# A change to a kernel

A Trainium2 kernel in raw Bass. Each change is traced through the code before it is run; then its result is given, and at the end why.

## The inputs

The reference program's inputs, by name, type and shape:

~~~text
L0_attn_hidden_states: float32 [16, 256, 128]
L0_attn_Wq: float32 [128, 1024]
L0_attn_Wkv: float32 [128, 2048]
L0_attn_Wo: float32 [1024, 128]
L0_attn_bo: float32 [128]
L0_ffn_signatures_raw: float32 [64, 128]
L0_ffn_knot_values: float32 [8]
L0_ffn_temperature: float32 [1]
L0_ffn_compress_w1: float32 [128, 32]
L0_ffn_compress_b1: float32 [32]
L0_ffn_compress_w2: float32 [32, 2]
L0_ffn_compress_b2: float32 [2]
L0_ffn_spline_w1: float32 [64, 2, 16]
L0_ffn_spline_b1: float32 [64, 16]
L0_ffn_spline_w2: float32 [64, 16, 1]
L0_ffn_spline_b2: float32 [64, 1]
L0_ffn_directions: float32 [64, 128]
L0_ffn_norm_gamma: float32 [128]
L0_ffn_norm_beta: float32 [128]
L0_ffn_output_scale: float32 [1]
L1_attn_wq_lin: float32 [128, 128]
L1_attn_bq_lin: float32 [128]
L1_attn_wk_lin: float32 [128, 128]
L1_attn_bk_lin: float32 [128]
L1_attn_wv_lin: float32 [128, 128]
L1_attn_bv_lin: float32 [128]
L1_attn_wq_loc: float32 [128, 128]
L1_attn_bq_loc: float32 [128]
L1_attn_wk_loc: float32 [128, 128]
L1_attn_bk_loc: float32 [128]
L1_attn_wv_loc: float32 [128, 128]
L1_attn_bv_loc: float32 [128]
L1_attn_wo: float32 [128, 128]
L1_attn_bo: float32 [128]
L1_attn_wg1: float32 [384, 128]
L1_attn_bg1: float32 [128]
L1_attn_wg2: float32 [128, 128]
L1_attn_bg2: float32 [128]
L1_attn_rel_bias: float32 [129, 16]
L1_attn_ln_g: float32 [128]
L1_attn_ln_b: float32 [128]
L1_ffn_ln_g: float32 [128]
L1_ffn_ln_b: float32 [128]
L1_ffn_Wq: float32 [128, 1024]
L1_ffn_Wk: float32 [128, 1024]
L1_ffn_Wv: float32 [128, 1024]
L1_ffn_q_scale: float32 [16, 1, 64]
L1_ffn_k_scale: float32 [16, 1, 64]
L1_ffn_Wo: float32 [1024, 128]
L1_ffn_gate_w: float32 [128, 8]
L1_ffn_gate_b: float32 [8]
L1_ffn_w1: float32 [8, 128, 512]
L1_ffn_b1: float32 [8, 512]
L1_ffn_w2: float32 [8, 512, 128]
L1_ffn_b2: float32 [8, 128]
~~~

## The kernel

This version passes the check below. Parts that the changes do not touch are left out, as marked.

~~~python
import concourse.bass as bass
from concourse import mybir
from contextlib import ExitStack
F32 = mybir.dt.float32
BF16 = mybir.dt.bfloat16
ALU = mybir.AluOpType
ACT = mybir.ActivationFunctionType
AX = mybir.AxisListType.X
NB, S, D = 16, 256, 128
P = 128
NT = S // P
NP = 2
TT = NP * NT
TOK = NP * S
NH, DH = 16, 64
NC = NH * DH // P
CL, TPC, KN = 8, 8, 8
TILES = CL * TPC
GRID, COMP = 16, 32
WH, WD = 16, 8
QT = 64
HALF = 32
KEY0 = [0, 32, 96, 128]
NE, FF = 8, 512
FC = FF // P
EPS = 1e-5
NEG = -1e30
CAUSAL_FILL = -1e9
TBL = 2 * GRID + GRID + GRID + 1 + D
COLS = {}
ROWS = {}
def _place(table, names):
    at = 0
    for name, n in names:
        table[name] = (at, n)
        at += n
    return at
N_COLS = _place(COLS, [("l1_g", 1), ("l1_b", 1), ("bq_lin", 1), ("bq_loc", 1), ("bk_loc", 1), ("bv_loc", 1),
                       ("bg1", 1), ("bg2", 1), ("f_g", 1), ("f_b", 1), ("cb1", 1), ("oscale", 1), ("temp", 1),
                       ("qs", NC), ("ks", NC), ("b1", NE * FC), ("headmask", WH)])
N_ROWS = _place(ROWS, [("bo0", D), ("gamma", D), ("beta", D), ("bk_lin", D), ("bv_lin", D), ("bo1", D),
                       ("f_g", D), ("f_b", D), ("gate_b", NE), ("knots", KN), ("jlo", KN - 1), ("jhi", KN - 1),
                       ("first", 8)])
def merged(*programs):
    live = [[next(g, None), g] for g in programs]
    while live := [x for x in live if x[0] is not None]:
        first = min(live, key=lambda x: x[0])
        first[0] = next(first[1], None)
def whole_net(nc, d):
    ctx = ExitStack()
    with ctx:
        def sb(name, shape, dt=F32):
            return ctx.enter_context(nc.sbuf_tensor(name, shape, dt))
        def sem(name):
            return ctx.enter_context(nc.semaphore(name))
        cols = sb("cols", [P, N_COLS])
        rows = sb("rows", [P, N_ROWS])
        ident = sb("ident", [P, P])
        ident_bf = sb("ident_bf", [P, P], BF16)
        causal = sb("causal", [P, P], BF16)
        A = sb("A", [P, NH, P])
# ... lines 62 to 67 left out
        w1a = sb("w1a", [P, 6, D])
# ... lines 69 to 71 left out
        bias_t = sb("bias_t", [P, 2, WH, P])
# ... lines 73 to 75 left out
        WB = 3
# ... lines 77 to 87 left out
        GQ = sb("GQ", [P, NH, S])
        OT0 = GQ[:, :, :].rearrange("p (c a) n -> p c a n", a=2)[:, :, 0, :]
        ETw = sb("ETw", [P, WH, P])
# ... lines 91 to 94 left out
        Sw = E0[:, :, :, :].rearrange("p a t (g n) -> p a (t g) n", n=P)
# ... lines 96 to 98 left out
        linT, winT = qlinT, q_e
# ... lines 100 to 109 left out
        hT = sb("hT", [P, TOK])
# ... lines 111 to 128 left out
        def part(n):
            used[0] += n
            return spare[:, used[0] - n:used[0]]
# ... lines 132 to 139 left out
        hh = part(TT * GRID).rearrange("p (t n) -> p t n", t=TT)
        vlin1 = sb("vlin1", [P, TT, 2, D])
        kv = sb("kv", [P, NP, 2, D])
        qloc = sb("qloc", [P, TOK])
        kloc = sb("kloc", [P, TOK])
        hidg, gt = qloc, kloc
        VM = sb("VM", [P, 2, WH * (P + WD)])
        nmw = sb("nmw", [P, 3, 4])
        rsw = sb("rsw", [P, 3, 4])
        xh = sb("xh", [P, TT, D])
        xn2 = sb("xn2", [P, TT, D])
        yo = xn2
        h2T = sb("h2T", [P, TOK])
        QK = sb("QK", [P, 2, NC, S])
        hid = QK[:, :, :, :].rearrange("p a (f b) n -> p a f (b n)", f=FC)
# ... lines 155 to 177 left out
        ps = ctx.enter_context(nc.psum_tensor("ps", [P, 8, 512], F32))
        bank1 = [ps[:, n, :] for n in range(4)]
        bank2 = [ps[:, 4 + n, :] for n in range(4)]
        def col(name, n=0, w=1):
            at = COLS[name][0] + n
            return cols[:, at:at + w]
        def row(name):
            at, n = ROWS[name]
            return rows[:, at:at + n]
        def row_t(name):
            at, n = ROWS[name]
            return rows[:, at:at + n].unsqueeze(1).broadcast_to((P, TT, n))
        def tri(ap, a):
            return ap.rearrange("p (a n) -> p a n", a=a)
        w_first = sem("w_first")
# ... lines 193 to 205 left out
        with nc.Block(no_gpsimd_drain=True) as block:
            @block.sync
            def _(sp):
                for dst, src in first_loads:
                    sp.dma_start(dst, src).then_inc(w_first, 16)
                for dst, src in second_loads:
                    sp.dma_start(dst, src).then_inc(w_second, 16)
            @block.gpsimd
            def _(pool):
                for n, (ap, value) in enumerate(((half_neg[:, :], -0.5), (vlin1[:, :, 1, :], 1.0), (gel[COMP:COMP + 1, :], 1.0),
                                                 (causal[:, :], 0.0), (VM[:, :, :], 0.0))):
                    nc.gpsimd.memset(ap, value).then_inc(setup_pool, 1)
                    pool.wait_ge(setup_pool, n + 1)
                nc.gpsimd.affine_select(out=causal[:, :], in_=causal[:, :], compare_op=ALU.is_ge, fill=CAUSAL_FILL,
                                        base=0, pattern=[[-1, P]], channel_multiplier=1)
            @block.vector
            def _(dve):
                n = [0]
                def link(ins):
                    n[0] += 1
                    ins.then_inc(setup_dve, 1)
                    dve.wait_ge(setup_dve, n[0])
                dve.wait_ge(w_first, 16 * len(first_loads))
                nc.vector.tensor_copy(ident_bf[:, :], ident[:, :])
                nc.vector.tensor_scalar(neg_bg2[:, :], col("bg2"), -1.0, None, ALU.mult)
                link(nc.vector.tensor_scalar(inv_t[:, :], col("temp"), 1e-6, None, ALU.add))
                link(nc.vector.reciprocal(inv_t[:, :], inv_t[:, :]))
                link(nc.vector.tensor_tensor(kqs[:, :], col("qs", 0, NC), col("ks", 0, NC), ALU.mult))
                link(nc.vector.tensor_scalar(kqs[:, :], kqs[:, :], 10.0, None, ALU.mult))
                k = row("knots")
                nc.vector.tensor_copy(knot_tab[:, 0, :], k[:, 0:KN - 1])
                nc.vector.tensor_tensor(knot_tab[:, 1, :], k[:, 1:KN], k[:, 0:KN - 1], ALU.subtract)
                nc.vector.tensor_copy(knot_tab[:, 2, :], row("jlo"))
                dve.wait_ge(a_ready, 4)
                sig = router[:, CL:CL + TILES]
                q, low = raw[:, 0:TILES], raw[:, TILES:2 * TILES]
                nc.vector.tensor_scalar(q, sig, 0.3, None, ALU.is_gt)
                link(nc.vector.tensor_scalar(low, sig, -0.3, None, ALU.is_lt))
                link(nc.vector.tensor_tensor(q, q, low, ALU.subtract))
                link(nc.vector.tensor_tensor(q, q, sig, ALU.subtract))
                link(nc.vector.tensor_tensor(sig, sig, q, ALU.add))
                by = sig.rearrange("p (c t) -> p t c", c=CL)
                total, neg = raw[:, 128:128 + CL], raw[:, 136:136 + CL]
                link(nc.vector.tensor_tensor(total, by[:, 0, :], by[:, 1, :], ALU.add))
                for t in range(2, TPC):
                    link(nc.vector.tensor_tensor(total, total, by[:, t, :], ALU.add))
                nc.vector.tensor_scalar(neg, total, 0.0, None, ALU.is_lt)
                link(nc.vector.tensor_scalar(total, total, 0.0, None, ALU.is_gt))
                link(nc.vector.tensor_tensor(router[:, 0:CL], total, neg, ALU.subtract))
            @block.tensor
            def _(pe):
                pe.wait_ge(w_first, 16 * len(first_loads))
                for u in range(4):
                    for h in range(4 * u, 4 * u + 4):
                        last = nc.tensor.matmul(bank1[u][:, (h % 4) * P:(h % 4 + 1) * P], wqT[:, h, :], wkT[:, h, :],
                                                start=True, stop=True)
                    last.then_inc(a_ready, 1)
            @block.scalar
            def _(act):
                for u in range(4):
                    act.wait_ge(a_ready, u + 1)
                    nc.scalar.activation(A[:, 4 * u:4 * u + 4, :], tri(bank1[u], 4), ACT.Copy).then_inc(a_copied, 1)
                act.wait_ge(a_copied, 4)
        names = """
            x_next x_taken
            proj0 proj0_act proj0_dve sc0 max0 exp0 ri0_ready norm0 tr0 et0_act et0_dve av0 ot0_act wo0_done y1_ready
            xb_ready dve1 ve1_ready rstd1_ready x1b_ready
            x1_ready x1tr x1T_ready route_ready gelu_ready compress_ready comp_ready sc_copied exp_c sel_ready exp_l
            hot_ready hot_tr hotT_ready got_ready x2_ready x2b_ready xn_ready xn_tr hT_ready
            lin_qk lin_v q_exp k_exp klin_raw qlin_ready klin_ready vlin_ready kv_done kv_copied lin_done lin_ready linT_ready
            loc_q loc_k qloc_ready kloc_ready qm_ready vm_ready vm_proj
            w_sc w_add w_max w_exp w_sum w_norm w_tr w_et w_av winT_ready
            g1_done g1_ready g2_done g_exp mixed o1_done x3_ready
            x3_taken dve2 dve2q acc_ready ve2_ready rstd2_ready xn2_ready tr2 hT2_ready
            v2_proj v2_copied qk_proj sq_ready ss_ready rn_ready qn_ready qk_tr q_copied k_copied
            sc2 max2 exp2 ri2_ready norm2 tr2e et2_act et2_dve av2 ot2_done wo2_done
            o2_ready o2_tr o2T_ready gate_done gl_ready gexp_done gate_ready gate_tr gateT_ready
            hid_done hid_ready out_done out_used y_ready y_stored w_e0 w_e1 w_e2
# ... lines 284 to 287 left out
        class Chain:
            def __init__(self, eng, name):
                self.eng, self.sem, self.n, self.key, self.step = eng, s[name], 0, 0.0, 0.0
            def at(self, key, until=None, steps=0):
                self.key, self.step = key, (until - key) / (steps + 1) if steps else 0.0
                return key
            def __call__(self, ins):
                self.n += 1
                ins.then_inc(self.sem, 1)
                self.key += self.step
                yield self.key
                self.eng.wait_ge(self.sem, self.n)
        K = dict(p0=0, p1=78, h0=12, h0d=3.2, w=190, wd=2.6, wb=24, g=246, v=4, v1=68, q=4, qd=2.1, h2=23, h2d=2.2,
                 o=130, e=138, ed=8, z=215)
        KN_W = 3.5
        def kp(b, u):
            return K[f"p{b}"] + 0.9 * u
        def k0(b, h):
            return K[f"p{b}"] + K["h0"] + K["h0d"] * h
        def kw(b, u):
            return K["w"] + K["wb"] * b + K["wd"] * u
        def kf(x):
            return k0(1, NH + 3) + 1 + (kw(0, 0) - k0(1, NH + 3) - 1) * x
        def second_at(b):
            return K["v1"] if b else K["v"]
        def kv2(b, u):
            return second_at(b) + u
        def kq(b, u):
            return second_at(b) + K["q"] + K["qd"] * u
        def k2(b, h):
            return second_at(b) + K["h2"] + K["h2d"] * h
        def kx(e):
            return K["e"] + K["ed"] * e
        NORM = {1: [k0(1, NH + 3) + 0.5, kf(0.66), kf(0.74), kf(0.81), K["g"] + 7],
                2: [0.1, K["o"] + 0.05, K["z"], K["z"] + KN_W + 2]}
        def first_sync(sp, next_pair):
            yield k0(1, NH)
            sp.wait_ge(s["sc0"], NP * NH)
            sp.wait_ge(s["xb_ready"], 1)
            sp.wait_ge(s["proj0"], NP * 12)
            sp.dma_start(xT[:, :, :], d["xT"][bass.ds(next_pair, 1), :, :, :].rearrange("a p t n -> (a p) t n"))\
                .then_inc(s["x_next"], 16)
            sp.dma_start(xr[:, :, :], d["xr"][bass.ds(next_pair, 1), :, :, :].rearrange("a p t n -> (a p) t n"))\
                .then_inc(s["x_next"], 16)
            yield 1000
            sp.wait_ge(s["x_next"], 32)
        def proj_bank(u):
            return bank1[u % 3]
        def first_pe(pe):
# ... lines 337 to 426 left out
            last.then_inc(s["lin_v"], 1)
            nc.tensor.matmul(bank1[1][:, :], w1a[:, 4, :], hT[:, :], start=True, stop=True).then_inc(s["loc_k"], 1)
            pe.wait_ge(s["vlin_ready"], 1)
            nc.tensor.matmul(bank1[0][:, :], w1a[:, 3, :], hT[:, :], start=True, stop=True).then_inc(s["loc_q"], 1)
            yield kf(0.94)
            pe.wait_ge(s["klin_ready"], 1)
# ... lines 433 to 439 left out
            pe.wait_ge(s["kv_copied"], 1)
            for j in range(2):
                for b in range(NP):
                    last = nc.tensor.matmul(bank1[3 - j][:, b * S:(b + 1) * S], kv[:, b, j, :], qlinT[:, b * S:(b + 1) * S],
                                            start=True, stop=True)
            last.then_inc(s["lin_done"], 1)
            pe.wait_ge(s["kloc_ready"], 1)
            pe.wait_ge(s["linT_ready"], 1)
            for b in range(NP):
                for u in range(8 + 2):
                    yield kw(b, u)
                    p, g = divmod(u, 4)
                    U = 8 * b + u
                    if u == 0:
                        if b:
                            pe.wait_ge(s["winT_ready"], b)
                        window_values(b, 0)
                    if u < 8:
                        pe.wait_ge(s["qm_ready"], 4 * b + g + 1)
                        if U >= 2:
                            pe.wait_ge(s["w_add"], U - 1)
                        for hd in range(4):
                            for j in range(2):
                                h, t = 4 * g + hd, 2 * p + j
                                k = b * S + KEY0[t]
                                last = nc.tensor.matmul(bank1[u % 2][QT * j:QT * (j + 1), hd * P:(hd + 1) * P],
                                                        GQ[:, h, t * QT:(t + 1) * QT], kloc[:, k:k + P],
                                                        start=True, stop=True)
                        last.then_inc(s["w_sc"], 1)
                    if u == 6:
                        window_out(b, 0)
                        window_values(b, 1)
                    if u >= 2:
                        V = U - 2
                        pe.wait_ge(s["w_norm"], V + 1)
                        if V >= 1:
                            pe.wait_ge(s["w_et"], V)
                        for hd in range(4):
                            last = nc.tensor.transpose(bank1[2][:, hd * P:(hd + 1) * P], Sw[:, V % 3, hd, :],
                                                       ident[:, :])
                        last.then_inc(s["w_tr"], 1)
                    if u == 9:
                        window_out(b, 1)
            yield K["g"]
            pe.wait_ge(s["winT_ready"], NP)
            for j, r in enumerate((linT, winT, hT[:, :])):
                last = nc.tensor.matmul(bank1[0][:, :], wg1[:, j, :], r, start=(j == 0), stop=(j == 2))
            last.then_inc(s["g1_done"], 1)
            pe.wait_ge(s["g1_ready"], 1)
            nc.tensor.matmul(bank1[1][:, :], wg2[:, :], hidg[:, :], start=True, stop=True).then_inc(s["g2_done"], 1)
            yield K["g"] + 5.5
            pe.wait_ge(s["mixed"], 1)
            for t in range(TT):
                last = nc.tensor.matmul(bank1[0][:, t * P:(t + 1) * P], gt[:, t * P:(t + 1) * P], wo1[:, :],
                                        start=True, stop=True)
            last.then_inc(s["o1_done"], 1)
        def window_out(b, pp):
            pe = nc.tensor
            pe.wait_ge(s["w_et"], 8 * b + 4 * (pp + 1))
            pe.wait_ge(s["vm_ready"], 2 * b + pp + 1)
            for j in range(2):
                t = 2 * pp + j
                for h in range(WH):
                    last = nc.tensor.matmul(bank1[3][:, t * QT:(t + 1) * QT], VM[:, j, h * P:(h + 1) * P],
                                            ETw[:, h, j * QT:(j + 1) * QT], start=(h == 0), stop=(h == WH - 1))
            last.then_inc(s["w_av"], 1)
        def window_values(b, pp):
            for j in range(2):
                k = b * S + KEY0[2 * pp + j]
                last = nc.tensor.matmul(bank1[3][:, pp * S + j * P:pp * S + (j + 1) * P], hT[:, k:k + P],
                                        w1a[:, 5, :], start=True, stop=True)
            last.then_inc(s["vm_proj"], 1)
        def et_wait(eng, name, b, g):
            eng.wait_ge(s[name + ("_dve" if g % 2 else "_act")], 8 * b + g // 2 + 1)
        def transposed(bank, src):
            for t in range(TT):
                last = nc.tensor.transpose(bank[:, t * P:(t + 1) * P], src[:, t, :], ident[:, :])
            return last
        def out_proj(bank, OT, wo):
            for t in range(NT):
                for c in range(NC):
                    last = nc.tensor.matmul(bank[:, t * P:(t + 1) * P], OT[:, c, t * P:(t + 1) * P], wo[:, c, :],
                                            start=(c == 0), stop=(c == NC - 1))
            return last
        def first_act(act):
            for b in range(NP):
# ... lines 526 to 537 left out
                for h in range(NH + 3):
                    yield k0(b, h)
                    if h < NH:
# ... lines 541 to 543 left out
                        for t in range(NT):
                            nc.scalar.activation(E0[:, h % 3, t, :], bank1[h % 2][:, t * S:(t + 1) * S], ACT.Exp,
                                                 bias=nm0[:, h, t:t + 1],
                                                 accum_out=rs0[:, h, t:t + 1]).then_inc(s["exp0"], 1)
                    g = h - 2
                    if 0 <= g < NH and g % 2 == 0:
                        act.wait_ge(s["tr0"], NH * b + g + 1)
                        if g >= 2:
                            act.wait_ge(s["av0"], NH * b + g - 1)
                        nc.scalar.activation(ET0[:, 0, :, :], tri(bank1[2], 2), ACT.Copy).then_inc(s["et0_act"], 1)
                    g = h - 3
                    if g >= 0 and g % 2:
# ... lines 556 to 562 left out
            nc.scalar.activation(gel[0:COMP, :], bank1[1][0:COMP, :], ACT.Gelu,
                                 bias=cols[0:COMP, COLS["cb1"][0]:COLS["cb1"][0] + 1]).then_inc(s["gelu_ready"], 1)
            act.wait_ge(s["compress_ready"], 1)
            nc.scalar.activation(comp[:, :, :].rearrange("p t n -> p (t n)"), bank1[3][:, 0:2 * TT], ACT.Tanh)\
# ... lines 567 to 579 left out
            act.wait_ge(s["loc_k"], 1)
            nc.scalar.activation(kloc[:, :], bank1[1], ACT.Identity, bias=col("bk_loc")).then_inc(s["kloc_ready"], 1)
            act.wait_ge(s["loc_q"], 1)
            nc.scalar.activation(qloc[:, :], bank1[0], ACT.Identity, bias=col("bq_loc")).then_inc(s["qloc_ready"], 1)
            yield kf(0.91)
            act.wait_ge(s["klin_raw"], 1)
            nc.scalar.activation(q_e, q_e, ACT.Exp).then_inc(s["q_exp"], 1)
            nc.scalar.activation(k_e, k_e, ACT.Exp).then_inc(s["k_exp"], 1)
            yield kf(0.94)
            act.wait_ge(s["kv_done"], 1)
            nc.scalar.activation(kv[:, :, :, :].rearrange("p b a n -> p (b a n)"), bank1[2], ACT.Copy)\
                .then_inc(s["kv_copied"], 1)
            for b in range(NP):
                for u in range(8 + 2):
                    yield kw(b, u)
                    U = 8 * b + u
                    if 1 <= u < 9:
                        v = (U - 1) % 3
                        act.wait_ge(s["w_max"], U)
                        for hd in range(4):
                            ins = nc.scalar.activation(Sw[:, v, hd, :], Sw[:, v, hd, :], ACT.Exp,
                                                       bias=nmw[:, v, hd:hd + 1], accum_out=rsw[:, v, hd:hd + 1])
                        ins.then_inc(s["w_exp"], 1)
                    if u >= 2:
                        g = (u - 2) % 4
                        act.wait_ge(s["w_tr"], U - 1)
                        if g == 0 and U > 2:
                            act.wait_ge(s["w_av"], (U - 2) // 4)
                        nc.scalar.activation(ETw[:, 4 * g:4 * g + 4, :], tri(bank1[2], 4), ACT.Copy)\
                            .then_inc(s["w_et"], 1)
            yield K["g"]
            act.wait_ge(s["g2_done"], 1)
            nc.scalar.activation(gt[:, :], bank1[1], ACT.Exp, bias=neg_bg2[:, :], scale=-1.0).then_inc(s["g_exp"], 1)
        def layer_norm(link, dve, src, dst, half, k):
            st, mv, ve, rstd = (st1, mv1, ve1, rstd1) if half == 1 else (st2, mv2, ve2, rstd2)
            key = NORM[half][k]
# ... lines 616 to 622 left out
            yield from link(ins)
            nc.vector.tensor_scalar(ve[:, :], mv[:, :, 1], EPS, None, ALU.add).then_inc(s[f"ve{half}_ready"], 1)
            yield key + 0.6 * KN_W
            dve.wait_ge(s[f"rstd{half}_ready"], k + 1)
# ... lines 627 to 629 left out
            return ins
        def rstd_step(pool, half, k):
            ve, rstd = (ve1, rstd1) if half == 1 else (ve2, rstd2)
            yield NORM[half][k] + 0.5 * KN_W
            pool.wait_ge(s[f"ve{half}_ready"], k + 1)
            nc.gpsimd.tensor_tensor(rstd[:, :], ve[:, :], half_neg[:, 0:TT], ALU.pow)\
                .then_inc(s[f"rstd{half}_ready"], 1)
# ... lines 637 to 653 left out
        def first_max(link, hot_):
            b = (P, TT, 8)
            yield from link(nc.vector.tensor_reduce(gmax[:, :], gates[:, :, :], AX, ALU.max))
            yield from link(nc.vector.tensor_tensor(gates[:, :, :], gates[:, :, :], gmax[:, :].unsqueeze(2).broadcast_to(b), ALU.is_ge))
            yield from link(nc.vector.tensor_tensor(gates[:, :, :], gates[:, :, :], row_t("first"), ALU.mult))
            yield from link(nc.vector.tensor_reduce(gmax[:, :], gates[:, :, :], AX, ALU.max))
            return nc.vector.tensor_tensor(hot_[:, :, :], gates[:, :, :], gmax[:, :].unsqueeze(2).broadcast_to(b), ALU.is_equal)
        def first_dve(dve, both):
            link = Chain(dve, "dve1")
            for b in range(NP):
                for u in range(1, 12, 2):
# ... lines 665 to 668 left out
                    if u < 8:
                        nc.vector.tensor_scalar(GQ[:, 2 * u:2 * u + 2, :], tri(proj_bank(u), 2), DH ** -0.5, None,
                                                ALU.mult).then_inc(s["proj0_dve"], 1)
                    else:
                        t, c = divmod(u - 8, 2)
# ... lines 674 to 717 left out
            for t in range(TT):
                ins = nc.vector.tensor_tensor(hot[:, t, :].rearrange("p (c l) -> p c l", c=CL),
                                              hot_c[:, t, :].unsqueeze(2).broadcast_to((P, CL, TPC)),
                                              hot_l[:, t, :].unsqueeze(1).broadcast_to((P, CL, TPC)), ALU.mult)
            ins.then_inc(s["hot_ready"], 1)
            yield link.at(kf(0.57), kf(0.66), 8)
            dve.wait_ge(s["hot_tr"], 1)
# ... lines 725 to 730 left out
            G = GRID
            def bc(ap):
                return ap.broadcast_to((P, TT, G))
# ... lines 734 to 752 left out
            ins = (yield from layer_norm(link, dve, y1, x2, 1, 2))
            ins.then_inc(s["x2_ready"], 1)
            dve.wait_ge(s["x2_ready"], 1)
            yield kf(0.81)
# ... lines 757 to 760 left out
            nc.vector.tensor_scalar(q_e, bank1[3], col("bq_lin"), 0.0, ALU.add, ALU.min)
            nc.vector.tensor_scalar(k_e, klin, 0.0, None, ALU.min).then_inc(s["klin_raw"], 1)
            dve.wait_ge(s["lin_v"], 1)
            nc.vector.tensor_tensor(vlin1[:, :, 0, :], tri(bank1[0], 4), row_t("bv_lin"), ALU.add)\
# ... lines 765 to 771 left out
            nc.vector.tensor_tensor(klin, k_e, klin, ALU.add).then_inc(s["klin_ready"], 1)
            yield link.at(kf(0.94), kw(0, 0), 3)
            dve.wait_ge(s["lin_done"], 1)
            yield from link(nc.vector.tensor_scalar(den[:, :], bank1[2], 1e-6, None, ALU.add))
            yield from link(nc.vector.reciprocal(den[:, :], den[:, :]))
            nc.vector.tensor_tensor(linT, bank1[3], den[:, :], ALU.mult).then_inc(s["linT_ready"], 1)
            def vm_copy(b, pp):
                dve.wait_ge(s["vm_proj"], 2 * b + pp + 1)
                for j in range(2):
                    src = bank1[3][:, pp * S + j * P:pp * S + (j + 1) * P]
                    dst = VM[:, j, :].rearrange("p (h n) -> p h n", h=WH)[:, :, 0:WD]
                    ins = nc.vector.tensor_copy(dst, src.rearrange("p (h n) -> p h n", h=WH))
                ins.then_inc(s["vm_ready"], 1)
            for b in range(NP):
                for u in range(8 + 2):
                    yield kw(b, u)
                    p, g = divmod(u, 4)
                    U = 8 * b + u
                    if u == 0:
                        vm_copy(b, 0)
                    if u < 8:
                        dve.wait_ge(s["w_sc"], U + 1)
                        if U >= 3:
                            dve.wait_ge(s["w_tr"], U - 2)
                        nc.vector.tensor_tensor(Sw[:, U % 3, :, :], tri(bank1[u % 2], 4),
                                                bias_t[:, p, 4 * g:4 * g + 4, :], ALU.add).then_inc(s["w_add"], 1)
                        dve.wait_ge(s["w_add"], U + 1)
                        nc.vector.tensor_reduce(nmw[:, U % 3, :], Sw[:, U % 3, :, :], AX, ALU.max, negate=True)\
                            .then_inc(s["w_max"], 1)
                    if 1 <= u < 9:
                        v = (U - 1) % 3
                        dve.wait_ge(s["w_exp"], U)
                        nc.vector.reciprocal(rsw[:, v, :], rsw[:, v, :]).then_inc(s["w_sum"], 1)
                    if u == 6:
                        vm_copy(b, 1)
                yield kw(b, 9) + 0.1
                dve.wait_ge(s["w_av"], 2 * (b + 1))
                nc.vector.tensor_scalar(winT[:, b * S:(b + 1) * S], bank1[3][:, 0:S], col("bv_loc"), None, ALU.add)\
                    .then_inc(s["winT_ready"], 1)
            yield link.at(K["g"], K["g"] + 5, 5)
            dve.wait_ge(s["g1_done"], 1)
            nc.vector.tensor_scalar(hidg[:, :], bank1[0], col("bg1"), 0.0, ALU.add, ALU.max)\
                .then_inc(s["g1_ready"], 1)
            dve.wait_ge(s["winT_ready"], NP)
            yield from link(nc.vector.tensor_tensor(linT, linT, winT, ALU.subtract))
            dve.wait_ge(s["g_exp"], 1)
            yield from link(nc.vector.tensor_scalar(gt[:, :], gt[:, :], 1.0, None, ALU.add))
            yield from link(nc.vector.reciprocal(gt[:, :], gt[:, :]))
            yield from link(nc.vector.tensor_tensor(gt[:, :], gt[:, :], linT, ALU.mult))
            nc.vector.tensor_tensor(gt[:, :], gt[:, :], winT, ALU.add).then_inc(s["mixed"], 1)
            yield K["g"] + 6
            dve.wait_ge(s["o1_done"], 1)
# ... lines 824 to 828 left out
        def first_pool(pool):
            yield 0
            nc.gpsimd.tensor_tensor(xb[:, :, :], xr[:, :, :], row_t("bo0"), ALU.add).then_inc(s["xb_ready"], 1)
            for b in range(NP):
                for h in range(1, NH + 1):
                    yield k0(b, h)
                    g = h - 1
                    pool.wait_ge(s["ri0_ready"], NH * b + g + 1)
                    nc.gpsimd.tensor_tensor(E0[:, g % 3, :, :], E0[:, g % 3, :, :],
                                            ri0[:, g, :].unsqueeze(2).broadcast_to((P, NT, S)), ALU.mult)\
                        .then_inc(s["norm0"], 1)
            yield from rstd_step(pool, 1, 0)
            yield kf(0.16)
            pool.wait_ge(s["x1_ready"], 1)
            nc.gpsimd.tensor_tensor(xb[:, :, :], x1[:, :, :], row_t("beta"), ALU.add).then_inc(s["x1b_ready"], 1)
            yield from rstd_step(pool, 1, 1)
            yield from rstd_step(pool, 1, 2)
            yield from rstd_step(pool, 1, 3)
            yield kf(0.90)
            pool.wait_ge(s["x2_ready"], 1)
            nc.gpsimd.tensor_tensor(xb[:, :, :], x2[:, :, :], x2[:, :, :], ALU.add).then_inc(s["x2b_ready"], 1)
            pool.wait_ge(s["x2b_ready"], 1)
            nc.gpsimd.tensor_tensor(xb[:, :, :], xb[:, :, :], row_t("bo1"), ALU.add).then_inc(s["x2b_ready"], 1)
            pool.wait_ge(s["qloc_ready"], 1)
            def masked(b, g):
                if b:
                    pool.wait_ge(s["w_sc"], 8 * b - 4 + g + 1)
                nc.gpsimd.tensor_tensor(GQ[:, 4 * g:4 * g + 4, :],
                                        qloc[:, b * S:(b + 1) * S].unsqueeze(1).broadcast_to((P, 4, S)),
                                        col("headmask", 4 * g, 4).unsqueeze(2).broadcast_to((P, 4, S)), ALU.mult)\
                    .then_inc(s["qm_ready"], 1)
            for g in range(4):
                masked(0, g)
            for b in range(NP):
                for u in range(8 + 1):
                    yield kw(b, u) + 0.05
                    U = 8 * b + u
                    if u >= 1:
                        v = (U - 1) % 3
                        pool.wait_ge(s["w_sum"], U)
                        nc.gpsimd.tensor_tensor(Sw[:, v, :, :], Sw[:, v, :, :],
                                                rsw[:, v, :].unsqueeze(2).broadcast_to((P, 4, P)), ALU.mult)\
                            .then_inc(s["w_norm"], 1)
                    if b == 0 and u >= 5:
                        masked(1, u - 5)
            yield K["g"] + 6
            yield from rstd_step(pool, 1, 4)
        QKU = [(half, kind, t) for half in range(2) for kind in range(2) for t in range(NT)]
        BLOCKS = [(0, 0), (1, 0), (1, 1)]
        def second_pe(pe):
            yield KN_W
# ... lines 880 to 993 left out
        def qk_bank(u):
            return bank2[(0, 1, 3)[u % 3]]
        def qk_wait(eng, b, v):
            kind = QKU[v][1]
            n = sum(1 for x in QKU[:v + 1] if x[1] == kind)
            eng.wait_ge(s["k_copied" if kind else "q_copied"], 4 * b + n)
# ... lines 1000 to 1167 left out
        def second_sync(sp, pair):
            for e in range(NE):
                yield kx(e - WB + 1) + 0.76 * K["ed"] if e >= WB else 0
                if e >= WB:
                    sp.wait_ge(s["out_done"], e - WB + 2)
                sp.dma_start(w1[:, e % WB, :], d["w1"][:, e, :]).then_inc(s[f"w_e{e % WB}"], 16)
                sp.dma_start(w2[:, e % WB, :, :], d["w2"][:, e, :, :]).then_inc(s[f"w_e{e % WB}"], 16)
            yield 1000
            sp.wait_ge(s["y_ready"], 1)
            sp.dma_start(d["y"][bass.ds(pair, 1), :, :, :].rearrange("a p t n -> (a p) t n"), yo[:, :, :])\
                .then_inc(s["y_stored"], 16)
            sp.wait_ge(s["y_stored"], 16)
        def body(first, second, i=0):
            def programs(eng, of_first, of_second):
                merged(*([of_first(eng)] if first else []), *([of_second(eng)] if second else []))
            with nc.Block(no_gpsimd_drain=True) as block:
                @block.vector
                def _(dve):
                    programs(dve, lambda e: first_dve(e, second), second_dve)
                @block.tensor
                def _(pe):
                    programs(pe, first_pe, second_pe)
                @block.scalar
                def _(act):
                    programs(act, first_act, second_act)
                @block.gpsimd
                def _(pool):
                    programs(pool, first_pool, second_pool)
                @block.sync
                def _(sp):
                    programs(sp, lambda e: first_sync(e, i + 2 if second else 1), lambda e: second_sync(e, i))
# ... lines 1199 to 1206 left out
def kernel(**inputs):
# ... lines 1208 to 1212 left out
    X = x["L0_attn_hidden_states"]
    pad = np.zeros((NP, D, S), f)
    def by_pair(a):
        return a.reshape(-1, NP, *a.shape[1:])
    XT = by_pair(np.concatenate([X.transpose(0, 2, 1), pad])).transpose(0, 2, 1, 3)
    XR = np.concatenate([X, pad.reshape(NP, S, D)]).reshape(-1, TT, P, D).transpose(0, 2, 1, 3)
    def chunks(w):
        return w.reshape(-1, P, w.shape[-1]).transpose(1, 0, 2)
    def heads_T(w):
        return w.reshape(D, NH, DH).transpose(2, 1, 0)
# ... lines 1223 to 1249 left out
    bias_t = np.where(seen[..., None], rel[np.where(seen, off, 0) + 2 * HALF], f(NEG)).transpose(0, 1, 3, 2)
# ... lines 1251 to 1270 left out
    d = {k: nc.dram_tensor("in_" + k, v.shape, F32, kind="ExternalInput").ap() for k, v in arrays.items()}
    d["y"] = nc.dram_tensor("out_y", (NB // NP, P, TT, D), F32, kind="ExternalOutput").ap()
# ... lines 1273 to 1276 left out
~~~

## The check

Each version is built for the chip and then run in the instruction-level simulator with its race detector on. The run must end, and the outputs must be finite and agree with the reference within bounds. A version can fail by a data race, a semaphore race, a deadlock, NaN or inf, wrong values, a read of memory that it has not written, or a refusal by the build. The simulator fills memory that was never written with NaN and refuses most reads of bytes that still belong to an earlier tile.

## Change 1, to the kernel above

~~~diff
--- before.py
+++ after.py
@@ -143,9 +143,10 @@
         qloc = sb("qloc", [P, TOK])
         kloc = sb("kloc", [P, TOK])
         hidg, gt = qloc, kloc
-        VM = sb("VM", [P, 2, WH * (P + WD)])
+        VW = sb("VW", [P, NP, 4, D])
         nmw = sb("nmw", [P, 3, 4])
-        rsw = sb("rsw", [P, 3, 4])
+        rsw = sb("rsw", [P, NP, 8 * 4])
+        win = sb("win", [P, NT, D])
         xh = sb("xh", [P, TT, D])
         xn2 = sb("xn2", [P, TT, D])
         yo = xn2
@@ -213,7 +214,7 @@
             @block.gpsimd
             def _(pool):
                 for n, (ap, value) in enumerate(((half_neg[:, :], -0.5), (vlin1[:, :, 1, :], 1.0), (gel[COMP:COMP + 1, :], 1.0),
-                                                 (causal[:, :], 0.0), (VM[:, :, :], 0.0))):
+                                                 (causal[:, :], 0.0))):
                     nc.gpsimd.memset(ap, value).then_inc(setup_pool, 1)
                     pool.wait_ge(setup_pool, n + 1)
                 nc.gpsimd.affine_select(out=causal[:, :], in_=causal[:, :], compare_op=ALU.is_ge, fill=CAUSAL_FILL,
@@ -274,7 +275,7 @@
             hot_ready hot_tr hotT_ready got_ready x2_ready x2b_ready xn_ready xn_tr hT_ready
             lin_qk lin_v q_exp k_exp klin_raw qlin_ready klin_ready vlin_ready kv_done kv_copied lin_done lin_ready linT_ready
             loc_q loc_k qloc_ready kloc_ready qm_ready vm_ready vm_proj
-            w_sc w_add w_max w_exp w_sum w_norm w_tr w_et w_av winT_ready
+            w_sc w_add w_max w_exp w_sum w_tr w_et w_av w_scaled win_tr winT_ready
             g1_done g1_ready g2_done g_exp mixed o1_done x3_ready
             x3_taken dve2 dve2q acc_ready ve2_ready rstd2_ready xn2_ready tr2 hT2_ready
             v2_proj v2_copied qk_proj sq_ready ss_ready rn_ready qn_ready qk_tr q_copied k_copied
@@ -446,14 +447,16 @@
             pe.wait_ge(s["kloc_ready"], 1)
             pe.wait_ge(s["linT_ready"], 1)
             for b in range(NP):
-                for u in range(8 + 2):
+                for t in range(4):
+                    k = b * S + KEY0[t]
+                    last = nc.tensor.matmul(bank1[3 - b][:, t * P:(t + 1) * P], hT[:, k:k + P], w1a[:, 5, :],
+                                            start=True, stop=True)
+                last.then_inc(s["vm_proj"], 1)
+            for b in range(NP):
+                for u in range(8 + 3):
                     yield kw(b, u)
                     p, g = divmod(u, 4)
                     U = 8 * b + u
-                    if u == 0:
-                        if b:
-                            pe.wait_ge(s["winT_ready"], b)
-                        window_values(b, 0)
                     if u < 8:
                         pe.wait_ge(s["qm_ready"], 4 * b + g + 1)
                         if U >= 2:
@@ -466,20 +469,34 @@
                                                         GQ[:, h, t * QT:(t + 1) * QT], kloc[:, k:k + P],
                                                         start=True, stop=True)
                         last.then_inc(s["w_sc"], 1)
-                    if u == 6:
-                        window_out(b, 0)
-                        window_values(b, 1)
-                    if u >= 2:
+                    if 2 <= u < 10:
                         V = U - 2
-                        pe.wait_ge(s["w_norm"], V + 1)
+                        pe.wait_ge(s["w_exp"], V + 1)
                         if V >= 1:
                             pe.wait_ge(s["w_et"], V)
+                        else:
+                            pe.wait_ge(s["vm_ready"], NP)
                         for hd in range(4):
                             last = nc.tensor.transpose(bank1[2][:, hd * P:(hd + 1) * P], Sw[:, V % 3, hd, :],
                                                        ident[:, :])
                         last.then_inc(s["w_tr"], 1)
-                    if u == 9:
-                        window_out(b, 1)
+                    if b and u == 2:
+                        window_T(b - 1)
+                    if u >= 3:
+                        V = U - 3
+                        pp, g = divmod(u - 3, 4)
+                        pe.wait_ge(s["w_et"], V + 1)
+                        if u == 3 and b:
+                            pe.wait_ge(s["winT_ready"], b)
+                        for hd in range(4):
+                            for j in range(2):
+                                h = 4 * g + hd
+                                last = nc.tensor.matmul(bank1[3][QT * j:QT * (j + 1), pp * P + WD * h:pp * P + WD * (h + 1)],
+                                                        ETw[:, h, j * QT:(j + 1) * QT],
+                                                        VW[:, b, 2 * pp + j, WD * h:WD * (h + 1)], start=True, stop=True)
+                        last.then_inc(s["w_av"], 1)
+            yield kw(NP - 1, 11)
+            window_T(NP - 1)
             yield K["g"]
             pe.wait_ge(s["winT_ready"], NP)
             for j, r in enumerate((linT, winT, hT[:, :])):
@@ -493,22 +510,11 @@
                 last = nc.tensor.matmul(bank1[0][:, t * P:(t + 1) * P], gt[:, t * P:(t + 1) * P], wo1[:, :],
                                         start=True, stop=True)
             last.then_inc(s["o1_done"], 1)
-        def window_out(b, pp):
-            pe = nc.tensor
-            pe.wait_ge(s["w_et"], 8 * b + 4 * (pp + 1))
-            pe.wait_ge(s["vm_ready"], 2 * b + pp + 1)
-            for j in range(2):
-                t = 2 * pp + j
-                for h in range(WH):
-                    last = nc.tensor.matmul(bank1[3][:, t * QT:(t + 1) * QT], VM[:, j, h * P:(h + 1) * P],
-                                            ETw[:, h, j * QT:(j + 1) * QT], start=(h == 0), stop=(h == WH - 1))
-            last.then_inc(s["w_av"], 1)
-        def window_values(b, pp):
-            for j in range(2):
-                k = b * S + KEY0[2 * pp + j]
-                last = nc.tensor.matmul(bank1[3][:, pp * S + j * P:pp * S + (j + 1) * P], hT[:, k:k + P],
-                                        w1a[:, 5, :], start=True, stop=True)
-            last.then_inc(s["vm_proj"], 1)
+        def window_T(b):
+            nc.tensor.wait_ge(s["w_scaled"], b + 1)
+            for t in range(NT):
+                last = nc.tensor.transpose(bank1[3][:, S + t * P:S + (t + 1) * P], win[:, t, :], ident[:, :])
+            last.then_inc(s["win_tr"], 1)
         def et_wait(eng, name, b, g):
             eng.wait_ge(s[name + ("_dve" if g % 2 else "_act")], 8 * b + g // 2 + 1)
         def transposed(bank, src):
@@ -590,21 +596,22 @@
             nc.scalar.activation(kv[:, :, :, :].rearrange("p b a n -> p (b a n)"), bank1[2], ACT.Copy)\
                 .then_inc(s["kv_copied"], 1)
             for b in range(NP):
-                for u in range(8 + 2):
+                for u in range(1, 8 + 2):
                     yield kw(b, u)
                     U = 8 * b + u
-                    if 1 <= u < 9:
+                    if u < 9:
                         v = (U - 1) % 3
                         act.wait_ge(s["w_max"], U)
                         for hd in range(4):
+                            r = 4 * (u - 1) + hd
                             ins = nc.scalar.activation(Sw[:, v, hd, :], Sw[:, v, hd, :], ACT.Exp,
-                                                       bias=nmw[:, v, hd:hd + 1], accum_out=rsw[:, v, hd:hd + 1])
+                                                       bias=nmw[:, v, hd:hd + 1], accum_out=rsw[:, b, r:r + 1])
                         ins.then_inc(s["w_exp"], 1)
                     if u >= 2:
                         g = (u - 2) % 4
                         act.wait_ge(s["w_tr"], U - 1)
-                        if g == 0 and U > 2:
-                            act.wait_ge(s["w_av"], (U - 2) // 4)
+                        if U >= 6:
+                            act.wait_ge(s["w_av"], U - 5)
                         nc.scalar.activation(ETw[:, 4 * g:4 * g + 4, :], tri(bank1[2], 4), ACT.Copy)\
                             .then_inc(s["w_et"], 1)
             yield K["g"]
@@ -775,39 +782,45 @@
             yield from link(nc.vector.tensor_scalar(den[:, :], bank1[2], 1e-6, None, ALU.add))
             yield from link(nc.vector.reciprocal(den[:, :], den[:, :]))
             nc.vector.tensor_tensor(linT, bank1[3], den[:, :], ALU.mult).then_inc(s["linT_ready"], 1)
-            def vm_copy(b, pp):
-                dve.wait_ge(s["vm_proj"], 2 * b + pp + 1)
-                for j in range(2):
-                    src = bank1[3][:, pp * S + j * P:pp * S + (j + 1) * P]
-                    dst = VM[:, j, :].rearrange("p (h n) -> p h n", h=WH)[:, :, 0:WD]
-                    ins = nc.vector.tensor_copy(dst, src.rearrange("p (h n) -> p h n", h=WH))
-                ins.then_inc(s["vm_ready"], 1)
-            for b in range(NP):
-                for u in range(8 + 2):
+            for b in range(NP):
+                dve.wait_ge(s["vm_proj"], b + 1)
+                nc.vector.tensor_copy(VW[:, b, :, :], tri(bank1[3 - b], 4)).then_inc(s["vm_ready"], 1)
+            def scaled(b):
+                dve.wait_ge(s["w_exp"], 8 * (b + 1))
+                nc.vector.reciprocal(rsw[:, b, :], rsw[:, b, :]).then_inc(s["w_sum"], 1)
+                dve.wait_ge(s["w_sum"], b + 1)
+                dve.wait_ge(s["w_av"], 8 * (b + 1))
+                if b:
+                    dve.wait_ge(s["win_tr"], b)
+                nc.vector.tensor_tensor(win[:, :, :].rearrange("p t (h n) -> p (t h) n", n=WD),
+                                        bank1[3][:, 0:S].rearrange("p (h n) -> p h n", n=WD),
+                                        rsw[:, b, :].unsqueeze(2).broadcast_to((P, NT * WH, WD)), ALU.mult)\
+                    .then_inc(s["w_scaled"], 1)
+            def win_biased(b):
+                dve.wait_ge(s["win_tr"], b + 1)
+                nc.vector.tensor_scalar(winT[:, b * S:(b + 1) * S], bank1[3][:, S:2 * S], col("bv_loc"), None, ALU.add)\
+                    .then_inc(s["winT_ready"], 1)
+            for b in range(NP):
+                for u in range(8):
                     yield kw(b, u)
                     p, g = divmod(u, 4)
                     U = 8 * b + u
-                    if u == 0:
-                        vm_copy(b, 0)
-                    if u < 8:
-                        dve.wait_ge(s["w_sc"], U + 1)
-                        if U >= 3:
-                            dve.wait_ge(s["w_tr"], U - 2)
-                        nc.vector.tensor_tensor(Sw[:, U % 3, :, :], tri(bank1[u % 2], 4),
-                                                bias_t[:, p, 4 * g:4 * g + 4, :], ALU.add).then_inc(s["w_add"], 1)
-                        dve.wait_ge(s["w_add"], U + 1)
-                        nc.vector.tensor_reduce(nmw[:, U % 3, :], Sw[:, U % 3, :, :], AX, ALU.max, negate=True)\
-                            .then_inc(s["w_max"], 1)
-                    if 1 <= u < 9:
-                        v = (U - 1) % 3
-                        dve.wait_ge(s["w_exp"], U)
-                        nc.vector.reciprocal(rsw[:, v, :], rsw[:, v, :]).then_inc(s["w_sum"], 1)
-                    if u == 6:
-                        vm_copy(b, 1)
-                yield kw(b, 9) + 0.1
-                dve.wait_ge(s["w_av"], 2 * (b + 1))
-                nc.vector.tensor_scalar(winT[:, b * S:(b + 1) * S], bank1[3][:, 0:S], col("bv_loc"), None, ALU.add)\
-                    .then_inc(s["winT_ready"], 1)
+                    dve.wait_ge(s["w_sc"], U + 1)
+                    if U >= 3:
+                        dve.wait_ge(s["w_tr"], U - 2)
+                    nc.vector.tensor_tensor(Sw[:, U % 3, :, :], tri(bank1[u % 2], 4),
+                                            bias_t[:, p, 4 * g:4 * g + 4, :], ALU.add).then_inc(s["w_add"], 1)
+                    if b and u == 2:
+                        win_biased(b - 1)
+                    dve.wait_ge(s["w_add"], U + 1)
+                    nc.vector.tensor_reduce(nmw[:, U % 3, :], Sw[:, U % 3, :, :], AX, ALU.max, negate=True)\
+                        .then_inc(s["w_max"], 1)
+                    if b and u == 1:
+                        scaled(b - 1)
+                yield kw(b, 10) + 0.1
+            scaled(NP - 1)
+            yield kw(NP - 1, 11)
+            win_biased(NP - 1)
             yield link.at(K["g"], K["g"] + 5, 5)
             dve.wait_ge(s["g1_done"], 1)
             nc.vector.tensor_scalar(hidg[:, :], bank1[0], col("bg1"), 0.0, ALU.add, ALU.max)\
@@ -860,17 +873,10 @@
             for g in range(4):
                 masked(0, g)
             for b in range(NP):
-                for u in range(8 + 1):
-                    yield kw(b, u) + 0.05
-                    U = 8 * b + u
-                    if u >= 1:
-                        v = (U - 1) % 3
-                        pool.wait_ge(s["w_sum"], U)
-                        nc.gpsimd.tensor_tensor(Sw[:, v, :, :], Sw[:, v, :, :],
-                                                rsw[:, v, :].unsqueeze(2).broadcast_to((P, 4, P)), ALU.mult)\
-                            .then_inc(s["w_norm"], 1)
-                    if b == 0 and u >= 5:
-                        masked(1, u - 5)
+                if b + 1 < NP:
+                    for g in range(4):
+                        yield kw(b, 5 + g) + 0.05
+                        masked(b + 1, g)
             yield K["g"] + 6
             yield from rstd_step(pool, 1, 4)
         QKU = [(half, kind, t) for half in range(2) for kind in range(2) for t in range(NT)]
~~~

### Trace

1. The diff, hunk by hunk.
- Buffers: `VM` goes; `VW` [P,2,4,128], `win` [P,2,128] and a wider `rsw` [P,2,32] come.
- Setup: the `VM` memset goes, so `setup_pool` ends at 4.
- Names: `w_norm` goes; `w_scaled` and `win_tr` come.
- PE values: both batches are projected up front, b=0 into `bank1[3]` and b=1 into `bank1[2]`.
- PE loop: 11 trips per b; transposes wait for `w_exp`; per-unit AV goes into `bank1[3]` columns 0:256; `window_T` writes columns 256:512.
- ACT: sums go to `rsw[:, b, r]`; the `ETw` reuse wait becomes `w_av` >= U-5.
- DVE: `VW` copies, `scaled`, `win_biased`.
- Pool: normalisation goes; `masked` for b=1 stays.

2. Space. `VM` freed 2*16*136*4 = 17408 bytes per partition. `VW` takes 4096, `win` 1024, and `rsw` grows from 48 to 256. The total shrinks. The semaphore list grows by one net; the printed names are around 130, against the 256 on the core, of which some are reserved.

3. Does anything still need the old zero fill? `VW[:, b, :, :]` is written whole by `tensor_copy` from `tri(bank1[3 - b], 4)`, four blocks of 128 columns, each written by a matmul over t=0..3. No byte of `VW` stays unwritten. The printed setup waits count `n + 1` inside the loop, so 4 replaces 5 consistently.

4. Are the banks free for the early values? `linT` is formed from `bank1[3]` and `den` from `bank1[2]`, both on DVE before `linT_ready`. PE has `pe.wait_ge(s["linT_ready"], 1)` before the values, and `den` completed through `link` earlier. Both banks are free. After the copies, the first new write to `bank1[2]` is the V=0 transpose, behind `pe.wait_ge(s["vm_ready"], NP)`. The first AV write to `bank1[3]` comes at u=3, later in the same PE program. Both DVE reads are therefore closed off.

5. Are layouts consistent? Unit u=4p+g, head h=4g+hd, query partition 64j+q. AV writes partitions `QT*j:QT*(j+1)`, columns `pp*P + WD*h`, with pp=p. Token 64*(2pp+j)+q equals 128pp plus the partition, so tile pp of `win` holds tokens 128pp onwards. The old `VM` put head h at 136h, which inside slice h*128 is column 8h; that agrees with `VW[..., WD*h:WD*(h+1)]`. Sums go to r=4*(u-1)+hd, where u-1 is the unit: 16p+h. `scaled` views the 256 columns as 32 groups of 8, index 16t+h. First r=0, a middle unit 5 gives r=20..23 (p=1, h=4..7), last r=31. These agree. Normalising after AV divides the same row by the same sum.

6. Do the matmul flags disturb one another? Each AV matmul is complete over K=128 with `start=True, stop=True`, so nothing accumulates. The Trainium skill's PSUM page states that `first_mm` clears bits, not data, over the bank and written quadrants. Columns written earlier keep their values. The j loop writes partitions 0–63 and 64–127, legal column-tile starts, and together 2*16*2 matmuls cover all of columns 0:256.

7. `Sw` reuse. DVE at U writes slot U%3 after `w_tr` >= U-2, meaning unit U-3 is transposed. With the Pool step gone, the remaining accesses by other engines are ACT exp after `w_max` and PE transpose after `w_exp` >= V+1. At U=3: `w_tr` >= 1, unit 0 read. At U=8: `w_tr` >= 6, unit 5 read. At U=15: 13, unit 12. No gap.

8. `bank1[2]` and `ETw`. Transpose V waits `w_et` >= V, so the ACT copy of V-1 is finished. The copy of V=U-2 overwrites slot V%4, last read by AV of V-4, count V-3=U-5. First case U=6: `w_av` >= 1. Across b: U=10 copies unit 8 and waits for 5, that is unit 4. Last, U=17: 12, unit 11. AV itself waits `w_et` >= V+1. Exact at every trip.

9. `bank1[3]` between batches. AV of unit 7 is at b=0, u=10 (U=10, V=7), giving `w_av`=8. `scaled(0)` waits `w_exp` >= 8 and `w_av` >= 8, then reads columns 0:256. PE next touches that bank in `window_T(0)` at b=1, u=2, behind `w_scaled` >= 1. `win_biased(0)` waits `win_tr` >= 1. PE AV of unit 8 at u=3 waits `winT_ready` >= 1, so neither the data nor the bank collides. For b=1, `scaled(1)` waits `w_av` >= 16 and `win_tr` >= 1 before overwriting `win`; `window_T(1)` waits `w_scaled` >= 2; `win_biased(1)` waits `win_tr` >= 2.

10. `rsw` hazards. The reciprocal on `rsw[:, b, :]` waits `w_exp` >= 8(b+1); ACT meanwhile writes only the other b. The reading multiply waits `w_sum` >= b+1, so the same-engine read after write is covered by a semaphore. Each changed semaphore is incremented by one engine only, in ascending order.

11. Could the boundary deadlock? DVE at b=1: u=0 needs `w_sc` 9; u=1 issues add and max of unit 9, then `scaled(0)`, whose `w_av` 8 precedes b=1 on PE. At u=2 DVE waits `w_sc` 11, adds, then `win_biased(0)` waits `win_tr` 1 before the max. PE at u=2 needs `w_add` 9, issues `w_sc` 11, then waits `w_exp` 9. ACT gets that from `w_max` 9, the max of unit 8 at DVE u=0. PE also waits `w_et` 8, from ACT b=0, u=9. Then `window_T(0)` finds `w_scaled` 1 from DVE u=1. No edge points forward.

12. Keys in `merged`. PE yields kw(0,10)=216, then kw(1,0)=214; DVE yields 216.1, then 214. So b=1 starts at about 216 on both. Could a second-half step near 215 close a cycle? New producers still come no later than consumers: `w_av` 8 at 216 before `scaled(0)` at 216.6 or its turn; `w_scaled` before PE u=2 at 219.2; `win_tr` before `win_biased` at 219.2. At the end PE `scaled` input comes at 240, DVE at 240.1, and `window_T(1)` and `win_biased(1)` both at 242.6. The bodies of the second half are partly left out, so their keys cannot be checked one by one; no printed line inverts an order.

13. Pool and `GQ`. `masked(1, g)` waits `w_sc` >= 5+g, the unit 4+g that last reads heads 4g..4g+3 of b=0. PE waits `qm_ready` >= 5+g for b=1. No wait was lost with the normalisation block, since Pool no longer touches `Sw`.

14. Tail. g1 writes `bank1[0]` after `winT_ready` 2; unit 14's add on that bank precedes exp, transpose and AV, all of which fed `winT_ready`. Unit 15's add on `bank1[1]` is covered likewise.

15. Operand legality. `scaled` has one PSUM input and one SBUF broadcast input with 32x8 shapes on both sides; `win_biased` is PSUM with a column scalar; no GpSimd operand is in PSUM; transposes are 128x128 fp32.

16. Forecast: no fault follows from any step. The riskiest new access is the AV of b=1 into `bank1[3]` while DVE drains the transposed half of that bank, and it is closed by `pe.wait_ge(s["winT_ready"], b)` at u=3. The version is expected to pass; the remaining risk lies in left-out lines.

Verdict before the run: it passes the check (chance of passing: 90 in 100).

### Result

The version passed the check.

## Why change 1 passed

A near version failed with a data race:

~~~text
PsumBankConflict: PSUM bank conflict (core 0): DVE READ(ps) and the earlier PE WRITE(ps) both use PSUM bank 2, partitions 0-31, and nothing orders them: the earlier instruction is PE instruction #396 and engine DVE is only synchronized with PE instructions through #388.
Prior Instruction I-1269 :  PE Matmult out=[dt.float32@ps_set+1408:[[4096, 128], [1, 128]]] in=[dt.float32@w1a_set+640:[[768, 128], [1, 128]], dt.float32@hT_set+384:[[512, 128], [1, 128]]] start_tensor_calc=True stop_tensor_calc=True tile_size=(128, 128) tile_position=(0, 0)  update:S[vm_proj]++1
[cut]
~~~

From that version to this one:

~~~diff
--- before.py
+++ after.py
@@ -445,4 +445,6 @@
                                             start=True, stop=True)
             last.then_inc(s["lin_done"], 1)
+            pe.wait_ge(s["kloc_ready"], 1)
+            pe.wait_ge(s["linT_ready"], 1)
             for b in range(NP):
                 for t in range(4):
~~~

The tightest new place is the values block that PE now issues right after `lin_done`: four matmuls for b=0 into `bank1[3]` and four for b=1 into `bank1[2]`. DVE still reads both banks at that point: `den` is formed from `bank1[2]` and `linT` from `bank1[3]`. What holds is `pe.wait_ge(s["linT_ready"], 1)` in front of the block, because DVE increments `linT_ready` on the multiply that follows the `den` chain.

The near version lacked that wait there. Its message names PE #396, a matmul updating `vm_proj`, output at `ps_set+1408`, which is bank 2, column 384: `t` = 3 of b=1, with `hT_set+384` = 256 + 128. DVE was synchronized only through #388. #396 is the eighth and last matmul of the values block, so #388 is likely the `lin_done` matmul, and the DVE read is likely the `den` operation, whose only printed wait is `lin_done`. The message does not print that DVE instruction.

The message decides that the pair is unordered. The Trainium skill's PSUM page says a TensorE write against a VectorE read of one bank and quadrant is a collision. The matmul would also replace the sums `den` needs. A chip run is not run. Before the change, values went to `bank1[3]` only, after the same wait.

The trace in hindsight. Step 4 decided it: it named `pe.wait_ge(s["linT_ready"], 1)` and both DVE reads, which is the protection the near version lacked. Step 16 ranked a different access, the b=1 AV in `bank1[3]`, as riskiest; its guard `winT_ready` is real, but the near run tests the step 4 place. The recounts hold: `w_av` >= U-5 gives 1, 5 and 12 at U = 6, 10 and 17, and `kw(0,10)` is 216 against `kw(1,0)` 214. Step 12 left the second half's merged order open because those bodies are partly left out; the pass settles that for the simulator's run, not for a chip.

To carry over. When matmuls are hoisted into PSUM banks that another engine has just been given to read, check that the wait for that reader's completion stands before the first hoisted write, for each bank used.
